# A change to a kernel

A Trainium2 kernel in raw Bass. Each change is traced through the code before it is run; then its result is given, and at the end why.

## The inputs

The reference program's inputs, by name, type and shape:

~~~text
x: float32 [8, 256, 144]
cond_1152: float32 [8, 144]
L0_cond_W_qkv: float32 [144, 432]
L0_cond_b_qkv: float32 [432]
L0_cond_W_proj: float32 [144, 144]
L0_cond_b_proj: float32 [144]
L0_cond_W_fc1: float32 [144, 576]
L0_cond_b_fc1: float32 [576]
L0_cond_W_fc2: float32 [576, 144]
L0_cond_b_fc2: float32 [144]
L0_cond_W_ada: float32 [144, 864]
L0_cond_b_ada: float32 [864]
L1_cond_P: float32 [144, 64]
L1_cond_W: float32 [2016, 144]
L1_cond_b: float32 [2016]
~~~

## The kernel

This version passes the check below. Parts that the changes do not touch are left out, as marked.

~~~python
from contextlib import ExitStack
import concourse.bass as bass
from concourse import mybir
F32 = mybir.dt.float32
BF16 = mybir.dt.bfloat16
ACT = mybir.ActivationFunctionType
ALU = mybir.AluOpType
AX = mybir.AxisListType
def cond_seq_program(nc, x, cond, w_qkv, b_qkv, w_proj, b_proj, w_fc1, b_fc1, w_fc2, b_fc2,
                     w_ada, b_ada, p_mat, w_rot, b_rot, out):
    B, L, C = x.shape
    H = 16
    D = C // H
# ... lines 14 to 16 left out
    LT = L // 128
# ... lines 18 to 23 left out
    SR = 6 * CB + 3
# ... lines 25 to 27 left out
    SQUARINGS = 14
    BP = B // 2
# ... lines 30 to 34 left out
    with ctx:
# ... lines 36 to 85 left out
        ef = sb("ef", [2 * R, BP, 2, 2 * R])
# ... lines 87 to 123 left out
        hrest = sb("hrest", [128, LT, 2, CB])
        hTa = sb("hTa", [128, 2, L])
        hTr = sb("hTr", [SR, 2, L], BF16)
# ... lines 127 to 129 left out
        qs = sb("qs", [128, 2, H, L], BF16)
        ks = sb("ks", [128, 2, H, L], BF16)
        ve = sb("ve", [128, 2, LT, H, 32])
        nm = sb("nm", [128, LT, H])
        nmb = sb("nmb", [128, LT, 2, H], BF16)
        nmT = sb("nmT", [2 * H, L], BF16)
        pex = sb("pex", [128, 4, 4, L])
        oT = sb("oT", [128, G, L])
        rden = sb("rden", [128, LT, H])
        otok = sb("otok", [128, LT, C + 1])
        oTa = sb("oTa", [128, L])
        oTb = sb("oTb", [CB + 1, L])
        res = sb("res", [128, LT, C])
# ... lines 143 to 146 left out
        x2c, osb = (late[:, at:at + 2 * LT * C].rearrange("p (s t c) -> p s t c", s=2, t=LT)
                    for at in (3 * L, 3 * L + 2 * LT * C))
        ps = [pb(f"ps{i}", [128, 512]) for i in range(2)]
        pst = [pb(f"pst{i}", [128, 4, L]) for i in range(2)]
        m6 = pb("m6", [128, 512])
        m7 = pb("m7", [128, 512])
        misc = {6: m6, 7: m7}
        S = {}
        def s(name):
# ... lines 156 to 166 stand in the diff
        class Shared:
            def __init__(self, stages, uses, first, base):
                self.where = {n: (bank, i, stages[st]) for bank, names in uses.items() for i, (n, st) in enumerate(names)}
                self.n = {bank: len(names) for bank, names in uses.items()}
# ... lines 171 to 174 left out
            def claim(self, pe, name, b):
                bank, k = self.at(name, b)
                if not (isinstance(k, int) and k == 0):
                    pe.wait_ge(s(f"bank{bank}_drained"), k)
                return misc[bank]
            def filled(self, ins, name):
                ins.then_inc(s(f"bank{self.where[name][0]}_filled"), 1)
            def skip(self, pe, name, b):
                self.claim(pe, name, b)
                pe.sem_inc(s(f"bank{self.where[name][0]}_filled"), 1)
                pe.sem_inc(s(f"bank{self.where[name][0]}_drained"), 1)
            def await_fill(self, eng, name, b):
                bank, k = self.at(name, b)
                eng.wait_ge(s(f"bank{bank}_filled"), k + 1)
                return misc[bank]
            def drained(self, ins, name):
                ins.then_inc(s(f"bank{self.where[name][0]}_drained"), 1)
            def await_drain(self, eng, name, b):
                bank, k = self.at(name, b)
                eng.wait_ge(s(f"bank{bank}_drained"), k + 1)
        def settled(eng, name):
            eng.sem_inc(s(f"{name}_passed"), 1)
        UA = Shared(A_STAGES, A_USES, A_FIRST, {6: 0, 7: 0})
        UB = Shared(B_STAGES, B_USES, B_FIRST, {bank: (A_LAST - A_FIRST + 1) * len(names) for bank, names in A_USES.items()})
        def real(b):
            return not isinstance(b, int) or 0 <= b < B
        def squares(t):
            return not isinstance(t, int) or 0 <= t < SQUARINGS // 2
        def later(b):
            return not isinstance(b, int) or b > 0
        def run(eng, first, last, lo, hi, turn):
            for t in range(first, lo):
                turn(t, t % 2)
            with eng.Fori(0, (hi - lo) // 2) as i:
                for u in range(2):
                    turn(i * 2 + (lo + u), (lo + u) % 2)
            for t in range(hi, last + 1):
                turn(t, t % 2)
# ... lines 213 to 218 stand in the diff
            return pst[e][0:R, :, :].rearrange("p (k a) l -> p k (a l)", k=2)[:, :, 0:2 * C]
        @block.sync
        def _(sp):
            sp.sem_inc(s("out_written"), 16)
# ... lines 223 to 264 left out
            def modulation(b, slot, at, n):
                if later(n):
                    sp.wait_ge(s("ms_loaded"), n * 16)
                    settled(sp, "sp")
                if not isinstance(n, int) or n >= 2:
                    sp.wait_ge(s("h_step"), n * 5 - 5)
                settled(sp, "sp")
# ... lines 272 to 279 stand in the diff
                    settled(sp, "sp")
                    sp.dma_start(qs[KS:KS + 2, (par + 1) % 2, :, :].rearrange("t h l -> t (h l)"), nmT[:, :]).then_inc(s("shift_loaded"), 16)
                if real(t + 2):
                    b = t + 2
                    UA.await_drain(sp, "qk2", b)
                    settled(sp, "sp")
                    if later(b):
# ... lines 287 to 295 left out
                    if real(t):
                        sp.wait_ge(s("exp_done"), t * 8 + 10)
                        settled(sp, "sp")
                    qkv = scr_qk.rearrange("t (k d h) n -> t k d (h n)", k=2, d=D)
                    for stack, which, runs in ((qs, 0, Q_RUNS), (ks, 1, K_RUNS)):
                        row = 0
                        for part, n, repeat in runs:
                            src = qkv[part:part + n, which]
                            if repeat > 1:
                                src = src.to_broadcast([repeat, D, H * L])
# ... lines 306 to 311 stand in the diff
                if real(t - 1):
                    sp.wait_ge(s("out_ready"), t)
                    settled(sp, "sp")
# ... lines 315 to 320 stand in the diff
        @block.gpsimd
        def _(pool):
            def zero_then_select(t, view, pattern, base, fill, name):
                nc.gpsimd.memset(t, 0.0).then_inc(s(name), 1)
# ... lines 325 to 339 left out
            nc.gpsimd.memset(otok[:, :, C:C + 1], 1.0).then_inc(s("h_one"), 1)
# ... lines 341 to 345 left out
            nc.gpsimd.memset(ve[:, :, :, :, :], 0.0).then_inc(s("ve_zeroed"), 1)
            pool.wait_ge(s("ve_zeroed"), 1)
            nc.gpsimd.memset(ve[:, :, :, :, D:D + 1], 1.0).then_inc(s("ve_zeroed"), 1)
# ... lines 349 to 352 left out
            with pool.Fori(0, R // 2) as i:
                for u in range(2):
                    done = i * 20 + 10 * u
                    def finished(ins):
                        ins.then_inc(s("sign_step"), 1)
# ... lines 358 to 379 left out
            def turn_b(t, par):
                if real(t):
                    UB.await_drain(pool, "fc2", t)
                    if not isinstance(t, int) or t >= 2:
                        pool.wait_ge(s("out_ready"), t - 1)
                    nc.gpsimd.tensor_tensor(x2c[:, par, :, :], xin[:, bass.ds(t * LT, LT), :], res[:, :, :], ALU.add).then_inc(s("x2_ready"), 1)
            run(pool, *B_TURNS, turn_b)
        @block.scalar
        def _(act):
            act.sem_inc(s("exp_done"), 2)
# ... lines 390 to 392 left out
            nc.scalar.copy(siluT_a[:, :], ps[0][:, 0:B]).then_inc(s("siluT_ready"), 1)
            nc.scalar.copy(siluT_b[:, :], ps[0][0:CB + 1, B:2 * B]).then_inc(s("siluT_ready"), 1)
            for i in range(4):
                act.wait_ge(s("wrTa_filled"), i + 1)
                nc.scalar.copy(wrT_a[:, :].rearrange("k (p r) -> k r p", r=VR)[:, 4 * i:4 * i + 4, :],
                               pst[i % 2][:, 0:2, :].rearrange("p a l -> p (a l)")[:, 0:4 * VP]
                               .rearrange("k (r p) -> k r p", p=VP)).then_inc(s("wrTa_ready"), 1)
            act.wait_ge(s("v_filled"), 1)
            for i in range(4):
                nc.scalar.copy(vsb[:, 504 * i:504 * i + 504], m6[32 * i:32 * i + B, 0:504]).then_inc(s("v_ready"), 1)
# ... lines 403 to 406 left out
            with act.Fori(0, R // 8) as i:
                for u in range(8):
                    act.wait_ge(s("elim_filled"), i * 16 + 2 * u + 2)
                    nc.scalar.copy(gm[:, R + 1:2 * R + 1], pst[1][0:R, 0, 0:R]).then_inc(s("inv_step"), 1)
            act.wait_ge(s("qn_ready"), 1)
            nc.scalar.activation(qn[:, 1:2], qn[:, 0:1], ACT.Sqrt).then_inc(s("qn_root"), 1)
# ... lines 413 to 419 stand in the diff
                u.drained(nc.scalar.copy(hTr[:, slot, :], m[0:SR, L:L + L // 2].bitcast(BF16)), "hT")
            def turn_a(t, par):
                def exps(g):
                    for mt in range(LT):
                        n = 2 * g + mt
                        act.wait_ge(s("scores_filled"), t * 8 + n + 1)
                        if mt == 0 and g >= 2:
                            UA.await_drain(act, f"oT{g - 2}", t)
                        nc.scalar.activation(pex[:, n % 4, :, :], pst[n % 2][:, :, :], ACT.Exp,
                                             scale=ATT_SCALE).then_inc(s("exp_done"), 1)
                def evac_oT(g):
                    m = UA.await_fill(act, f"oT{g}", t)
                    if g == 0 and later(t):
                        UA.await_drain(act, "tt1", t - 1)
                    UA.drained(nc.scalar.copy(oT[:, g, :], m[:, 0:L]), f"oT{g}")
                if real(t):
                    exps(0)
# ... lines 437 to 442 stand in the diff
                    evac_oT(3)
                if real(t + 2):
                    b = t + 2
                    m = UA.await_fill(act, "qk01", b)
                    if later(b):
# ... lines 448 to 451 left out
                    UA.drained(nc.scalar.copy(parts[:, 0, 0:2, :], both), "qk01")
                    m = UA.await_fill(act, "qk2", b)
                    nc.scalar.copy(qk32[:, 2, :], m[0:QC, 0:L])
                    UA.drained(nc.scalar.copy(parts[:, 0, 2, :], m[0:QC, 0:L]), "qk2")
                if real(t):
# ... lines 457 to 464 stand in the diff
            def turn_b(t, par):
                if real(t + 1):
                    b = t + 1
                    act.wait_ge(s("fc1_filled"), b + 1)
                    slot = (par + 1) % 2
                    if not isinstance(b, int) or b >= 2:
                        UB.await_drain(act, "fc2", b - 2)
                    nc.scalar.activation(gT[0:96, slot, 0:4, :], pst[slot][0:96, :, :], ACT.Gelu_apprx_tanh)
                    nc.scalar.activation(gT[0:96, slot, 4:6, :], ps[slot][0:96, :].rearrange("p (c l) -> p c l", c=2),
                                         ACT.Gelu_apprx_tanh).then_inc(s("gelu_done"), 1)
                if real(t - 1):
                    m = UB.await_fill(act, "x2T", t - 1)
                    nc.scalar.copy(x2Ta[:, :], m[:, 0:L])
                    UB.drained(nc.scalar.copy(x2Tb[:, :], m[0:CB, L:2 * L]), "x2T")
                    m = UB.await_fill(act, "z", t - 1)
                    UB.drained(nc.scalar.copy(zT[:, :], m[0:R, 0:L]), "z")
                if real(t + 2):
                    evac_hT(UB, t + 2, par)
            run(act, *B_TURNS, turn_b)
        @block.vector
        def _(dve):
            steps = [0]
            def then(ins, name="dve_step"):
                steps[0] += 1
                ins.then_inc(s("dve_step"), 1)
                dve.wait_ge(s("dve_step"), steps[0])
            dve.sem_inc(s("max_done"), 2)
            dve.wait_ge(s("wqkv_loaded"), 48)
            def by_channel(src, dst):
                for k in range(2):
                    nc.vector.tensor_copy(dst[:, C * k:C * k + C].rearrange("p (d h) -> p d h", h=H),
                                          src[:, C * k:C * k + C].rearrange("p (h d) -> p d h", d=D)).then_inc(s("wqk_ready"), 1)
# ... lines 497 to 500 left out
            nc.vector.tensor_tensor(silu[:, 0:C], csb[:, :], crec[:, :], ALU.mult).then_inc(s("silu_ready"), 1)
            for i in range(2):
                dve.wait_ge(s("ada_filled"), i + 1)
                nc.vector.tensor_copy(ada[:, 432 * i:432 * i + 432], ps[i][0:B, 0:432]).then_inc(s("ada_copied"), 1)
            dve.wait_ge(s("ada_copied"), 2)
            for i in (1, 4):
                nc.vector.tensor_scalar(ada[:, C * i:C * i + C], ada[:, C * i:C * i + C], 1.0, None, ALU.add).then_inc(s("ada_ready"), 1)
            for i in range(4):
                dve.wait_ge(s("wrTb_filled"), i + 1)
                nc.vector.tensor_copy(wrT_b[0:CB, :].rearrange("k (p r) -> k r p", r=VR)[:, 4 * i:4 * i + 4, :],
                                      ps[i % 2][0:CB, 0:4 * VP].rearrange("k (r p) -> k r p", p=VP)).then_inc(s("wrTb_ready"), 1)
            def statistics(n):
# ... lines 513 to 518 left out
                nc.vector.tensor_scalar(lnv[:, :], mv[:, :, 1], ATT_EPS, None, ALU.add).then_inc(s("lnv_ready"), 1)
# ... lines 520 to 538 left out
            nc.vector.tensor_copy(pT[:, :], pst[1][0:R, 0, 0:C]).then_inc(s("pT_ready"), 1)
            dve.wait_ge(s("ew_ready"), 3)
            then(nc.vector.reciprocal(rp[:, :], gm[0:1, 0:1]))
            nc.vector.tensor_scalar(ew[0:1, 0:R - 1], gm[0:1, 1:R], rp[0:1, 0:1], -1.0, ALU.mult, ALU.mult).then_inc(s("ew_set"), 1)
            state = pst[0][0:R, 0, 1:R + 1]
            def eliminated(i, u):
                dve.wait_ge(s("elim_filled"), i * 16 + 2 * u + 1)
                nc.vector.reciprocal(rp[:, :], state[0:1, 0:1]).then_inc(s("pivot"), 1)
# ... lines 547 to 549 left out
                nc.vector.tensor_scalar(ew[0:1, 0:R - 1], state[0:1, 1:R], rp[0:1, 0:1], -1.0, ALU.mult, ALU.mult).then_inc(s("ew_set"), 1)
# ... lines 551 to 556 left out
            nc.vector.tensor_copy(linvT[:, :], pst[1][0:R, 0, 0:R]).then_inc(s("linvT_ready"), 1)
# ... lines 558 to 560 left out
            nc.vector.tensor_reduce(qn[:, 0:1], qsq[:, :], AX.X, ALU.add).then_inc(s("qn_ready"), 1)
            dve.wait_ge(s("qn_root"), 1)
            then(nc.vector.reciprocal(qn[:, 2:3], qn[:, 1:2]))
            then(nc.vector.tensor_tensor(qn[:, 3:4], qn[:, 2:3], qn[:, 2:3], ALU.mult))
            then(nc.vector.tensor_tensor(qn[:, 4:5], qn[:, 3:4], qn[:, 0:1], ALU.mult))
            then(nc.vector.tensor_scalar(qn[:, 5:6], qn[:, 4:5], -0.5, 1.5, ALU.mult, ALU.add))
            then(nc.vector.tensor_tensor(qn[:, 6:7], qn[:, 5:6], qn[:, 2:3], ALU.mult))
            then(nc.vector.tensor_scalar(qt[0:R, :], qtu[:, :], qn[:, 6:7], None, ALU.mult))
            nc.vector.tensor_copy(qt[R:2 * R, :], qt[0:R, :]).then_inc(s("qt_ready"), 1)
            dve.wait_ge(s("q_filled"), 1)
            then(nc.vector.tensor_copy(qa[:, :], pst[1][:, 0, 0:R]))
            nc.vector.tensor_copy(qb[:, :], pst[1][0:CB, 0, R:2 * R]).then_inc(s("q_ready"), 1)
            nc.vector.tensor_scalar(q1[:, 0, 0:R], qa[0:R, :], 0.5, None, ALU.mult).then_inc(s("q_ready"), 1)
            def scaled_matrix():
# ... lines 575 to 580 left out
                then(nc.vector.tensor_tensor(q0[:, :, :], ub[:, :, :], blocks(pst[0]), ALU.subtract))
                for i in range(2):
                    nc.vector.tensor_scalar(aa[:, :, i, :], q0[:, :, :], (-1.0) ** i * 2.0 ** -SQUARINGS, None, ALU.mult).then_inc(s("aa_ready"), 1)
            def polynomial():
# ... lines 585 to 587 left out
                then(nc.vector.tensor_copy(a2[:, :, :], blocks(pst[1])))
                then(nc.vector.scalar_tensor_tensor(out=q0[:, :, :], in0=a2[:, :, :], scalar=1.0 / 24, in1=half_i[:, :, :], op0=ALU.mult, op1=ALU.add))
                for i in range(2):
                    nc.vector.scalar_tensor_tensor(out=qq[:, :, i, :], in0=aa[:, :, i, :], scalar=1.0 / 6, in1=q0[:, :, :],
                                                   op0=ALU.mult, op1=ALU.add).then_inc(s("qq_ready"), 1)
            def exponential_of_scaled():
                dve.wait_ge(s("e0_filled"), 1)
# ... lines 595 to 609 stand in the diff
                then(nc.vector.tensor_reduce(scol[:, :], sdia[:, :], AX.X, ALU.add))
                then(nc.vector.tensor_scalar(ss[0:R, :], srow[:, :], scol[:, 0:1], None, ALU.mult))
                then(nc.vector.tensor_copy(ss[R:2 * R, :], ss[0:R, :]))
                for e in range(2):
                    half = slice(R * e, R * e + R)
                    nc.vector.tensor_tensor(efs[half, :, :], ef[half, :, 1, half], ss[half, :].unsqueeze(1).to_broadcast([R, BP, R]),
                                            ALU.mult).then_inc(s("efs_ready"), 1)
# ... lines 617 to 621 left out
            def wide(v):
                return v.unsqueeze(1).to_broadcast([128, LT, C])
            def modulate(n, slot, u, b):
                dve.wait_ge(s("normed"), n + 1)
                dve.wait_ge(s("ms_loaded"), n * 16 + 16)
                nc.vector.tensor_tensor(hs[:, :, :], hb[:, :, :], wide(ms[:, slot, C:2 * C]), ALU.mult).then_inc(s("scaled"), 1)
                dve.wait_ge(s("scaled"), n + 1)
                if later(b):
                    u.await_drain(dve, "hT", b - 1)
                nc.vector.tensor_tensor(h[:, :, :], hs[:, :, :], wide(ms[:, slot, 0:C]), ALU.add).then_inc(s("h_step"), 1)
                rem = h[:, :, 128:C]
                def stacked(first, count):
                    return hr[:, :, CB * first:CB * (first + count)].rearrange("p t (i c) -> p t i c", c=CB)
                def repeated(v, count):
                    return v.unsqueeze(2).to_broadcast([128, LT, count, CB])
                dve.wait_ge(s("h_step"), n * 5 + 1)
                nc.vector.tensor_copy(stacked(0, 3), repeated(rem, 3)).then_inc(s("h_step"), 1)
                dve.wait_ge(s("h_step"), n * 5 + 2)
                nc.vector.tensor_tensor(hrest[:, :, 0, :], rem, hr[:, :, 0:CB], ALU.subtract).then_inc(s("h_step"), 1)
                dve.wait_ge(s("h_step"), n * 5 + 3)
                nc.vector.tensor_copy(stacked(3, 2), repeated(hrest[:, :, 0, :], 2)).then_inc(s("h_step"), 1)
                dve.wait_ge(s("h_step"), n * 5 + 4)
                nc.vector.tensor_tensor(hr[:, :, 5 * CB:6 * CB], hrest[:, :, 0, :], hr[:, :, 3 * CB:4 * CB], ALU.subtract).then_inc(s("h_step"), 1)
            def normalise(b, n):
                if later(n):
                    dve.wait_ge(s("scaled"), n)
                for t in range(LT):
                    i = b * LT + t
                    ins = nc.vector.tensor_scalar(hb[:, t, :], xin[:, bass.ds(i, 1), :].rearrange("p a c -> p (a c)"),
                                                  mv[:, bass.ds(i, 1), 0], rstd[:, bass.ds(i, 1)],
                                                  ALU.subtract, ALU.mult)
                ins.then_inc(s("normed"), 1)
            def gated(m, b, which):
                return nc.vector.tensor_tensor(res[:, :, :], m[:, 0:LT * C].rearrange("p (t c) -> p t c", t=LT),
                                               gates[:, which, bass.ds(b, 1), :].to_broadcast([128, LT, C]), ALU.mult)
            def turn_a(t, par):
                def maxima(us):
                    for u in us:
                        if real(t + 1):
                            k, lt = u // 2, u % 2
# ... lines 662 to 667 stand in the diff
                squared(0, 1, t)
                maxima(range(12, 16))
                if real(t + 1):
                    b = t + 1
                    dve.wait_ge(s("max_done"), b * 16 + 18)
# ... lines 673 to 682 stand in the diff
                    nc.vector.tensor_tensor(qkr[:, :, :], qk32[:, :, :], parts[:, 0, :, :], ALU.subtract).then_inc(s("rest_ready"), 1)
                    dve.wait_ge(s("rest_ready"), b + 1)
                    if later(b):
                        dve.wait_ge(s("parts_written"), b * 48)
# ... lines 687 to 709 stand in the diff
                    UA.drained(gated(m, t, 0), "proj")
# ... lines 711 to 720 stand in the diff
            dve.wait_ge(s("h_one"), 2)
            run(dve, *A_TURNS, turn_a)
            dve.wait_ge(s("x1_ready"), B + 1)
            statistics(2)
            nc.vector.memset(gT[96:97, :, :, :], 1.0).then_inc(s("gT_one"), 1)
            rotated_basis()
            def turn_b(t, par):
                if real(t + 2):
                    normalise(t + 2, t + 2 + B)
                    modulate(t + 2 + B, par, UB, t + 2)
                if real(t):
                    m = UB.await_fill(dve, "fc2", t)
                    if later(t):
                        dve.wait_ge(s("x2_ready"), t)
                    UB.drained(gated(m, t, 1), "fc2")
                if real(t - 1):
                    b = t - 1
                    m = UB.await_fill(dve, "w", b)
                    if not isinstance(t, int) or b >= 2:
                        dve.wait_ge(s("out_written"), b * 16)
                    dve.wait_ge(s("x2_ready"), b + 1)
                    slot = (par + 1) % 2
                    nc.vector.tensor_tensor(osb[:, slot, :, :], m[:, 0:LT * C].rearrange("p (t c) -> p t c", t=LT),
                                            x2c[:, slot, :, :], ALU.add).then_inc(s("out_ready"), 1)
# ... lines 745 to 748 left out
        def _(pe):
# ... lines 750 to 755 left out
            tr(ps[0][0:CB + 1, B:2 * B], silu[:, 128:C + 1], ident[0:B, 0:B]).then_inc(s("siluT_filled"), 1)
            pe.wait_ge(s("siluT_ready"), 2)
            pe.wait_ge(s("wada_loaded"), 48)
            for i in range(2):
                mm(ps[i][0:B, 0:432], siluT_a[:, :], wada_a[:, 432 * i:432 * i + 432], start=True, stop=False)
                mm(ps[i][0:B, 0:432], siluT_b[:, :], wada_b[:, 432 * i:432 * i + 432], start=False, stop=True).then_inc(s("ada_filled"), 1)
# ... lines 762 to 782 left out
            tr(pst[1][0:R, 0, 0:128], pa[:, :], ident[:, :])
            tr(pst[1][0:R, 0, 128:C], pbm[:, :], ident[0:CB, 0:CB])
            mm(pst[0][0:R, 0, 0:R], pa[:, :], pa[:, :], start=True, stop=False)
            mm(pst[0][0:R, 0, 0:R], pbm[:, :], pbm[:, :], start=False, stop=True).then_inc(s("gram_filled"), 1)
            pe.wait_ge(s("pT_ready"), 1)
            with pe.Fori(0, R // 8) as i:
                for u in range(8):
                    pe.wait_ge(s("ew_set"), i * 8 + u + 1)
                    settled(pe, "pe")
                    mm(pst[0][0:R, 0, 0:R + 1], ew[:, :], gm[:, 0:R + 1], start=True, stop=True).then_inc(s("elim_filled"), 1)
                    pe.wait_ge(s("inv_step"), i * 8 + u + 1)
                    settled(pe, "pe")
                    mm(pst[1][0:R, 0, 0:R], ew[:, :], gm[:, R + 1:2 * R + 1], start=True, stop=True).then_inc(s("elim_filled"), 1)
            pe.wait_ge(s("inv_step"), R + 1)
            tr(pst[1][0:R, 0, 0:R], gm[:, R + 1:2 * R + 1], ident[0:R, 0:R]).then_inc(s("linvT_filled"), 1)
            pe.wait_ge(s("linvT_ready"), 1)
            mm(pst[0][0:R, 0, 0:C], linvT[:, :], pT[:, :], start=True, stop=True).then_inc(s("qtu_filled"), 1)
            pe.wait_ge(s("qt_ready"), 1)
            tr(pst[1][:, 0, 0:R], qt[0:R, 0:128], ident[0:R, 0:R])
            tr(pst[1][0:CB, 0, R:2 * R], qt[0:R, 128:C], ident[0:R, 0:R]).then_inc(s("q_filled"), 1)
            def transpose_upper():
                pe.wait_ge(s("ub_ready"), 2)
                for p in range(BP):
                    last = tr(blocks(pst[0])[:, p, :], ub[:, p, :], ident[:, :])
                last.then_inc(s("upT_filled"), 1)
            def square_matrix():
                pe.wait_ge(s("aa_ready"), 2)
                for p in range(BP):
                    last = mm(blocks(pst[1])[:, p, :], aa[:, p, 1, :], aa[:, p, 0, :], start=True, stop=True)
                last.then_inc(s("a2_filled"), 1)
            def times_square():
                pe.wait_ge(s("qq_ready"), 2)
                o = pst[0][:, :, :].rearrange("p a (e n) -> p a e n", e=2)
                for p in range(BP):
                    for e in range(2):
                        last = mm(o[:, p, e, :], a2[:, p, :], qq[:, p, e, :], start=True, stop=True)
                last.then_inc(s("e0_filled"), 1)
            def rotate_basis():
                pe.wait_ge(s("efs_ready"), 2)
# ... lines 822 to 827 left out
            def two_chunks(m, src):
                for lt in range(LT):
                    tr(m[:, 128 * lt:128 * lt + 128], src[:, lt, 0:128], ident[:, :])
                    k = src.shape[2] - 128
                    last = tr(m[0:k, L + 128 * lt:L + 128 * lt + 128], src[:, lt, 128:128 + k], ident[:, :])
                return last
            def project(o, a, b, wa, wb):
                mm(o, a, wa, start=True, stop=False)
                return mm(o, b, wb, start=False, stop=True)
            def transpose_h(u, b, n):
                pe.wait_ge(s("h_step"), n * 5 + 5)
                m = u.claim(pe, "hT", b)
                for lt in range(LT):
                    tr(m[:, 128 * lt:128 * lt + 128], h[:, lt, 0:128], ident[:, :])
                    last = tr(m[0:SR, L + 64 * lt:L + 64 * lt + 64].bitcast(BF16), hr[:, lt, :], identb[:, :])
                u.filled(last, "hT")
# ... lines 844 to 848 left out
            def turn_a(t, par):
                def use(name, b, make):
                    if real(b):
                        make(b)
                    else:
                        UA.skip(pe, name, b)
                def qk(name, chunks):
                    def make(b):
                        UA.await_drain(pe, "hT", b)
                        m = UA.claim(pe, name, b)
                        for c in chunks:
                            cols = slice(QC * c, QC * c + QC)
                            last = project(m[0:QC, (c % 2) * L:(c % 2) * L + L], wqk_a[:, cols], wqk_r[:, cols],
                                           hTa[:, par, :], hTr[:, par, :])
                        UA.filled(last, name)
                    use(name, t + 2, make)
                def by_token(lt):
                    def make(b):
                        UA.await_drain(pe, "oT3", b)
                        m = UA.claim(pe, f"tt{lt}", b)
                        for g in range(G):
                            last = tr(m[:, 128 * g:128 * g + 128], oT[:, g, 128 * lt:128 * lt + 128], ident[:, :])
                        UA.filled(last, f"tt{lt}")
                    use(f"tt{lt}", t, make)
                def max_scores(us):
                    if not real(t + 1):
                        return
                    slot = (par + 1) % 2
                    if us[0] == 0:
                        pe.wait_ge(s("stacks_loaded"), (t + 1) * 96 + 96)
# ... lines 879 to 896 stand in the diff
                    UA.filled(two_chunks(m, otok), "oc")
                def projection(b):
                    UA.await_drain(pe, "oc", b)
                    m = UA.claim(pe, "proj", b)
                    for lt in range(LT):
                        rows = slice(128 * lt, 128 * lt + 128)
                        last = project(m[:, C * lt:C * lt + C], oTa[:, rows], oTb[:, rows], wp_a[:, :], wp_b[:, :])
                    UA.filled(last, "proj")
                def scores(g):
                    if not real(t):
# ... lines 907 to 912 stand in the diff
                        n = 2 * g + mt
                        pe.wait_ge(s("exp_done"), t * 8 + n + 1)
                        for j in range(4):
                            last = mm(pst[n % 2][:, j, :], ks[0:KS + 2, par, 4 * g + j, 128 * mt:128 * mt + 128],
                                      qs[0:KS + 2, par, 4 * g + j, :], start=True, stop=True)
                        last.then_inc(s("scores_filled"), 1)
                def weighted(g):
                    def make(b):
                        m = UA.claim(pe, f"oT{g}", b)
                        for mt in range(LT):
                            pe.wait_ge(s("exp_done"), b * 8 + 2 * g + mt + 3)
                            for j in range(4):
                                last = mm(m[32 * j:32 * j + 32, 0:L], ve[:, par, mt, 4 * g + j, :], pex[:, (2 * g + mt) % 4, j, :],
                                          start=(mt == 0), stop=(mt == LT - 1))
                        UA.filled(last, f"oT{g}")
                    use(f"oT{g}", t, make)
                def shift(b):
                    pe.wait_ge(s("shift_ready"), b + 1)
                    m = UA.claim(pe, "nmT", b)
                    for lt in range(LT):
# ... lines 933 to 959 stand in the diff
                weighted(0)
                max_scores(range(2, 4))
# ... lines 962 to 967 stand in the diff
                max_scores(range(8, 10))
                weighted(2)
                max_scores(range(10, 12))
                square(0, 1)
                weighted(3)
                max_scores(range(12, 14))
# ... lines 974 to 988 stand in the diff
            pe.wait_ge(s("exp_done"), 8 * B + 2)
            rotate_basis()
            def turn_b(t, par):
                def use(name, b, make):
                    if real(b):
                        make(b)
                    else:
                        UB.skip(pe, name, b)
                def up_projection():
                    b, slot = t + 1, (par + 1) % 2
                    if not real(b):
                        return
                    UB.await_drain(pe, "hT", b)
                    if not isinstance(b, int) or b >= 2:
                        pe.wait_ge(s("gelu_done"), b - 1)
                    for c in range(FC):
                        o = pst[slot][0:96, c, :] if c < 4 else ps[slot][0:96, L * (c - 4):L * (c - 4) + L]
                        cols = slice(96 * c, 96 * c + 96)
                        last = project(o, wfc1_a[:, cols], wfc1_r[:, cols], hTa[:, slot, :], hTr[:, slot, :])
                    last.then_inc(s("fc1_filled"), 1)
                def x2_channels(b):
                    pe.wait_ge(s("x2_ready"), b + 1)
                    m = UB.claim(pe, "x2T", b)
                    UB.filled(two_chunks(m, x2c[:, (par + 1) % 2, :, :]), "x2T")
                def down_projection(b):
                    pe.wait_ge(s("gelu_done"), b + 1)
                    m = UB.claim(pe, "fc2", b)
                    for lt in range(LT):
                        for c in range(FC):
                            k = 97 if c == FC - 1 else 96
                            last = mm(m[:, C * lt:C * lt + C], gT[0:k, par, c, 128 * lt:128 * lt + 128], wfc2[0:k, c, :],
                                      start=(c == 0), stop=(c == FC - 1))
                    UB.filled(last, "fc2")
                def coordinates(b):
                    UB.await_drain(pe, "x2T", b)
                    m = UB.claim(pe, "z", b)
                    UB.filled(project(m[0:R, 0:L], qa[:, :], qb[:, :], x2Ta[:, :], x2Tb[:, :]), "z")
                def rotation(b):
                    UB.await_drain(pe, "z", b)
# ... lines 1028 to 1060 left out
~~~

## The check

Each version is built for the chip and then run in the instruction-level simulator with its race detector on. The run must end, and the outputs must be finite and agree with the reference within bounds. A version can fail by a data race, a semaphore race, a deadlock, NaN or inf, wrong values, a read of memory that it has not written, or a refusal by the build. The simulator fills memory that was never written with NaN and refuses most reads of bytes that still belong to an earlier tile.

## Change 1, to the kernel above

~~~diff
--- before.py
+++ after.py
@@ -156,11 +156,10 @@
             if name not in S:
                 S[name] = sem(name)
             return S[name]
-        A_STAGES = {"X": 0, "P": 0, "S": 0, "M": 1, "F": 2, "N": 3}
-        A_USES = {6: [("sq00", "S"), ("sq01", "S"), ("qk01", "F"), ("nmT", "M"), ("tt0", "P"), ("sq10", "S"), ("oc", "P"),
-                      ("hT", "N"), ("sq11", "S")],
-                  7: [("oT0", "X"), ("oT1", "X"), ("oT2", "X"), ("oT3", "X"), ("qk2", "F"), ("tt1", "P"), ("v", "F"), ("proj", "P")]}
-        A_FIRST, A_LAST = -3, B - 1
+        A_STAGES = {"X": 0, "P": 0, "S": 0, "M": 1, "F": 2, "N": 2}
+        A_USES = {6: [("sq00", "S"), ("hT", "N"), ("sq01", "S"), ("qk01", "F"), ("nmT", "M"), ("tt0", "P"), ("oc", "P")],
+                  7: [("oT0", "X"), ("oT1", "X"), ("oT2", "X"), ("oT3", "X"), ("qk2", "F"), ("tt1", "P"), ("proj", "P")]}
+        A_FIRST, A_LAST = -2, B - 1
         B_STAGES = {"R": -1, "D": 0, "U": 1, "N": 2}
         B_USES = {6: [("x2T", "R"), ("hT", "N"), ("w", "R")], 7: [("fc2", "D"), ("z", "R")]}
         B_FIRST, B_LAST = -2, B
@@ -213,6 +212,7 @@
         A_TURNS = (A_FIRST, A_LAST, 1, 5)
         B_TURNS = (B_FIRST, B_LAST, 1, 5)
         block = ctx.enter_context(nc.Block())
+        values_psum = pst[0][:, 0:2, :].rearrange("p a l -> p (a l)")[:, 0:LT * C]
         def blocks(bank):
             return bank[:, 0:2, :].rearrange("p a (b n) -> p (a b) n", n=2 * R)
         def rotated(e):
@@ -272,8 +272,6 @@
                 sp.dma_start(ms[:, slot, :], scr_ada[bass.ds(b, 1), at:at + 2 * C].rearrange("a n -> (a n)").partition_broadcast(128)
                              ).then_inc(s("ms_loaded"), 16)
             def turn_a(t, par):
-                if real(t + 3):
-                    modulation(t + 3, (par + 1) % 2, 0, t + 3)
                 if real(t + 1):
                     b = t + 1
                     UA.await_drain(sp, "nmT", b)
@@ -306,6 +304,8 @@
                             rows = D * n * repeat
                             sp.dma_start(stack[row:row + rows, par, :, :].rearrange("p h l -> p (h l)"), src).then_inc(s("stacks_loaded"), 16)
                             row += rows
+                if real(t + 3):
+                    modulation(t + 3, (par + 1) % 2, 0, t + 3)
             def turn_b(t, par):
                 if real(t + 2):
                     modulation(t + 2, par, 3 * C, t + 2 + B)
@@ -315,6 +315,7 @@
                     if not isinstance(t, int) or t >= 2:
                         sp.wait_ge(s("out_written"), t * 16)
                     sp.dma_start(out[bass.ds(t - 1, 1)].rearrange("a (t p) c -> p (a t) c", p=128), osb[:, (par + 1) % 2, :, :]).then_inc(s("out_written"), 16)
+            modulation(0, 0, 0, 0)
             run(sp, *A_TURNS, turn_a)
             run(sp, *B_TURNS, turn_b)
             sp.wait_ge(s("out_written"), 16 * B + 16)
@@ -413,7 +414,7 @@
             def evac_hT(u, b, slot):
                 m = u.await_fill(act, "hT", b)
                 if u is UA and (not isinstance(b, int) or b >= 2):
-                    UA.await_drain(act, "v", b - 2)
+                    act.wait_ge(s("values_filled"), b - 1)
                 if u is UB and (not isinstance(b, int) or b >= 2):
                     act.wait_ge(s("fc1_filled"), b - 1)
                 nc.scalar.copy(hTa[:, slot, :], m[:, 0:L])
@@ -437,6 +438,9 @@
                     exps(1)
                     evac_oT(0)
                     exps(2)
+                if real(t + 2):
+                    evac_hT(UA, t + 2, par)
+                if real(t):
                     evac_oT(1)
                     exps(3)
                     evac_oT(2)
@@ -457,8 +461,6 @@
                     m = UA.await_fill(act, "oc", t)
                     nc.scalar.copy(oTa[:, :], m[:, 0:L])
                     UA.drained(nc.scalar.copy(oTb[:, :], m[0:CB + 1, L:2 * L]), "oc")
-                if real(t + 3):
-                    evac_hT(UA, t + 3, (par + 1) % 2)
             run(act, *A_TURNS, turn_a)
             act.wait_ge(s("lnv_ready"), 2)
             nc.scalar.activation(lns[:, :], lnv[:, :], ACT.Sqrt).then_inc(s("lns_ready"), 1)
@@ -595,15 +597,23 @@
                 nc.vector.tensor_tensor(ef[:, :, :, :].rearrange("p b e n -> p (b e n)"), pst[0][:, :, :].rearrange("p a l -> p (a l)"),
                                         aa[:, :, :, :].rearrange("p b e n -> p (b e n)"), ALU.add).then_inc(s("ef_ready"), 1)
             def squared(level, i, t):
-                if squares(t):
-                    name = f"sq{level}{i}"
-                    m = UA.await_fill(dve, name, t)
-                    e = ef[:, 2 * i:2 * i + 2, :, :].rearrange("p b e n -> p (b e n)")
-                    UA.drained(nc.vector.scalar_tensor_tensor(out=e, in0=e, scalar=2.0, in1=m[:, :], op0=ALU.mult, op1=ALU.add), name)
+                if not squares(t):
+                    return
+                if level == 0:
+                    m = UA.await_fill(dve, f"sq0{i}", t)
+                else:
+                    m = ps[i]
+                    dve.wait_ge(s(f"sq1{i}_filled"), t + 1)
+                e = ef[:, 2 * i:2 * i + 2, :, :].rearrange("p b e n -> p (b e n)")
+                ins = nc.vector.scalar_tensor_tensor(out=e, in0=e, scalar=2.0, in1=m[:, :], op0=ALU.mult, op1=ALU.add)
+                if level == 0:
+                    UA.drained(ins, f"sq0{i}")
+                else:
+                    ins.then_inc(s(f"sq1{i}_drained"), 1)
             def rotated_basis():
                 dve.wait_ge(s("pivot_kept"), R)
                 for i in range(2):
-                    UA.await_drain(dve, f"sq1{i}", SQUARINGS // 2 - 1)
+                    dve.wait_ge(s(f"sq1{i}_drained"), SQUARINGS // 2)
                 then(nc.vector.tensor_scalar(sdia[:, :], pm[:, :], 0.0, 2.0, ALU.is_lt, ALU.mult))
                 then(nc.vector.tensor_scalar(srow[:, :], sdia[:, :], 1.0, None, ALU.subtract))
                 then(nc.vector.tensor_tensor(sdia[:, :], srow[:, :], ident[0:R, 0:R], ALU.mult))
@@ -662,6 +672,11 @@
                             dve.wait_ge(s("max_filled"), (t + 1) * 16 + u + 1)
                             nc.vector.tensor_reduce(nm[:, lt, 2 * k:2 * k + 2], ps[u % 2][:, :].rearrange("p (h l) -> p h l", h=2),
                                                     AX.X, ALU.max, negate=True).then_inc(s("max_done"), 1)
+                if isinstance(t, int) and t in (-2, -1):
+                    (scaled_matrix if t == -2 else polynomial)()
+                if real(t + 2):
+                    normalise(t + 2, t + 2)
+                    modulate(t + 2, par, UA, t + 2)
                 maxima(range(0, 6))
                 squared(0, 0, t)
                 maxima(range(6, 12))
@@ -673,10 +688,21 @@
                     nc.vector.tensor_copy(nmb[:, :, 0, :], nm[:, :, :]).then_inc(s("shift_high"), 1)
                     dve.wait_ge(s("shift_high"), b + 1)
                     nc.vector.tensor_tensor(nmb[:, :, 1, :], nm[:, :, :], nmb[:, :, 0, :], ALU.subtract).then_inc(s("shift_ready"), 1)
+                squared(1, 0, t)
+                if real(t + 1):
+                    b = t + 1
                     m = UA.await_fill(dve, "nmT", b)
                     if later(b):
                         dve.wait_ge(s("shift_loaded"), b * 16)
                     UA.drained(nc.vector.tensor_copy(nmT[:, :], m[0:2 * H, 0:L // 2].bitcast(BF16)), "nmT")
+                if real(t):
+                    for lt in range(LT):
+                        m = UA.await_fill(dve, f"tt{lt}", t)
+                        mh = m[:, :].rearrange("p (h e) -> p h e", e=32)
+                        nc.vector.reciprocal(rden[:, lt, :], mh[:, :, D]).then_inc(s("rden_ready"), 1)
+                        dve.wait_ge(s("rden_ready"), t * LT + lt + 1)
+                        UA.drained(nc.vector.tensor_tensor(otok[:, lt, 0:C].rearrange("p (h d) -> p h d", d=D), mh[:, :, 0:D],
+                                                           rden[:, lt, :].unsqueeze(2).to_broadcast([128, H, D]), ALU.mult), f"tt{lt}")
                 if real(t + 2):
                     b = t + 2
                     UA.await_drain(dve, "qk2", b)
@@ -687,23 +713,12 @@
                     nc.vector.tensor_copy(parts[:, 1, :, :], qkr[:, :, :]).then_inc(s("mid_ready"), 1)
                     dve.wait_ge(s("mid_ready"), b + 1)
                     nc.vector.tensor_tensor(parts[:, 2, :, :], qkr[:, :, :], parts[:, 1, :, :], ALU.subtract).then_inc(s("low_ready"), 1)
-                if real(t):
-                    for lt in range(LT):
-                        m = UA.await_fill(dve, f"tt{lt}", t)
-                        mh = m[:, :].rearrange("p (h e) -> p h e", e=32)
-                        nc.vector.reciprocal(rden[:, lt, :], mh[:, :, D]).then_inc(s("rden_ready"), 1)
-                        dve.wait_ge(s("rden_ready"), t * LT + lt + 1)
-                        UA.drained(nc.vector.tensor_tensor(otok[:, lt, 0:C].rearrange("p (h d) -> p h d", d=D), mh[:, :, 0:D],
-                                                           rden[:, lt, :].unsqueeze(2).to_broadcast([128, H, D]), ALU.mult), f"tt{lt}")
-                squared(1, 0, t)
+                squared(1, 1, t)
                 if real(t + 2):
-                    m = UA.await_fill(dve, "v", t + 2)
+                    dve.wait_ge(s("values_filled"), t + 3)
                     if real(t):
                         UA.await_drain(dve, "oT3", t)
-                    UA.drained(nc.vector.tensor_copy(ve[:, par, :, :, 0:D], m[:, 0:LT * C].rearrange("p (t h d) -> p t h d", t=LT, d=D)), "v")
-                if real(t + 3):
-                    normalise(t + 3, t + 3)
-                    modulate(t + 3, (par + 1) % 2, UA, t + 3)
+                    nc.vector.tensor_copy(ve[:, par, :, :, 0:D], values_psum.rearrange("p (t h d) -> p t h d", t=LT, d=D)).then_inc(s("values_used"), 1)
                 if real(t):
                     m = UA.await_fill(dve, "proj", t)
                     dve.wait_ge(s("x1_ready"), t + 1)
@@ -711,10 +726,8 @@
                     UA.await_drain(dve, "proj", t)
                     xb = xin[:, bass.ds(t * LT, LT), :]
                     nc.vector.tensor_tensor(xb, xb, res[:, :, :], ALU.add).then_inc(s("x1_ready"), 1)
-                squared(1, 1, t)
-                for turn, step in ((-3, scaled_matrix), (-2, polynomial), (-1, exponential_of_scaled)):
-                    if isinstance(t, int) and t == turn:
-                        step()
+                if isinstance(t, int) and t == -1:
+                    exponential_of_scaled()
             dve.sem_inc(s("x1_ready"), 1)
             dve.wait_ge(s("gates_loaded"), 32)
             dve.wait_ge(s("ve_zeroed"), 2)
@@ -879,18 +892,21 @@
                     for u in us:
                         k, lt = u // 2, u % 2
                         pe.wait_ge(s("max_done"), (t + 1) * 16 + u + 1)
+                        if u < 2 and later(t) and squares(t - 1):
+                            pe.wait_ge(s(f"sq1{u}_drained"), t)
                         for i in range(2):
                             hd = 2 * k + i
                             last = mm(ps[u % 2][:, L * i:L * i + L], qs[0:KS, slot, hd, 128 * lt:128 * lt + 128],
                                       ks[0:KS, slot, hd, :], start=True, stop=True)
                         last.then_inc(s("max_filled"), 1)
                 def values(b):
-                    m = UA.claim(pe, "v", b)
+                    if real(t):
+                        pe.wait_ge(s("exp_done"), t * 8 + 9)
                     for lt in range(LT):
                         rows = slice(128 * lt, 128 * lt + 128)
-                        last = project(m[:, C * lt:C * lt + C], hTa[:, par, rows], hTr[:, par, rows],
+                        last = project(values_psum[:, C * lt:C * lt + C], hTa[:, par, rows], hTr[:, par, rows],
                                        wqkv_a[:, 2 * C:3 * C], wqkv_r[:, 2 * C:3 * C])
-                    UA.filled(last, "v")
+                    last.then_inc(s("values_filled"), 1)
                 def channels(b):
                     UA.await_drain(pe, "tt1", b)
                     m = UA.claim(pe, "oc", b)
@@ -907,6 +923,8 @@
                         return
                     if g == 0:
                         pe.wait_ge(s("shift_loaded"), t * 16 + 16)
+                        if real(t + 1):
+                            pe.wait_ge(s("values_used"), t + 2)
                         if not later(t):
                             pe.wait_ge(s("ef_ready"), 1)
                     for mt in range(LT):
@@ -933,27 +951,32 @@
                         last = tr(m[0:2 * H, 64 * lt:64 * lt + 64].bitcast(BF16), nmb[:, lt, :, :].rearrange("p a h -> p (a h)"), identb[:, :])
                     UA.filled(last, "nmT")
                 def square(level, i):
-                    name = f"sq{level}{i}"
                     if not squares(t):
-                        UA.skip(pe, name, t)
+                        if level == 0:
+                            UA.skip(pe, f"sq0{i}", t)
                         return
                     if level == 1:
                         UA.await_drain(pe, f"sq0{i}", t)
-                    elif later(t):
-                        UA.await_drain(pe, f"sq1{i}", t - 1)
+                        pe.wait_ge(s("max_done"), (t + 1) * 16 + 17 + i)
+                        m = ps[i]
                     else:
-                        pe.wait_ge(s("ef_ready"), 1)
-                    m = UA.claim(pe, name, t)
+                        if later(t):
+                            pe.wait_ge(s(f"sq1{i}_drained"), t)
+                        else:
+                            pe.wait_ge(s("ef_ready"), 1)
+                        m = UA.claim(pe, f"sq0{i}", t)
                     o = m[:, :].rearrange("p (b e n) -> p b e n", b=2, e=2)
                     for b in range(2):
                         for e in range(2):
                             last = mm(o[:, b, e, :], ef[:, 2 * i + b, 1 - e, :], ef[:, 2 * i + b, e, :], start=True, stop=True)
-                    UA.filled(last, name)
+                    if level == 0:
+                        UA.filled(last, f"sq0{i}")
+                    else:
+                        last.then_inc(s(f"sq1{i}_filled"), 1)
                 def next_hT(b):
                     transpose_h(UA, b, b)
-                for turn, step in ((-3, transpose_upper), (-2, square_matrix), (-1, times_square)):
-                    if isinstance(t, int) and t == turn:
-                        step()
+                if isinstance(t, int) and t == -2:
+                    transpose_upper()
                 scores(0)
                 scores(1)
                 max_scores(range(0, 2))
@@ -962,6 +985,7 @@
                 scores(2)
                 max_scores(range(4, 6))
                 square(0, 0)
+                use("hT", t + 2, next_hT)
                 weighted(1)
                 max_scores(range(6, 8))
                 scores(3)
@@ -974,15 +998,17 @@
                 qk("qk01", (0, 1))
                 max_scores(range(14, 16))
                 qk("qk2", (2,))
+                square(1, 0)
                 use("nmT", t + 1, shift)
+                square(1, 1)
                 by_token(0)
                 by_token(1)
-                square(1, 0)
-                use("v", t + 2, values)
+                if real(t + 2):
+                    values(t + 2)
                 use("oc", t, channels)
                 use("proj", t, projection)
-                use("hT", t + 3, next_hT)
-                square(1, 1)
+                if isinstance(t, int) and t in (-2, -1):
+                    (square_matrix if t == -2 else times_square)()
             run(pe, *A_TURNS, turn_a)
             pe.wait_ge(s("mlp_loaded"), 80)
             pe.wait_ge(s("gT_one"), 1)
~~~

### Trace

1. The diff, hunk by hunk.
 - Tables: bank 6 becomes sq00, hT, sq01, qk01, nmT, tt0, oc. Bank 7 becomes oT0 to oT3, qk2, tt1, proj. hT moves to stage 2, A_FIRST to -2; "v", sq10 and sq11 leave the shared banks.
 - `values_psum`: a view of `pst[0][:, 0:2, :]`, first LT*C columns.
 - SP: `modulation(t + 3)` moves to the end of turn_a, and `modulation(0, 0, 0, 0)` comes before the run.
 - ACT: evac_hT waits on `values_filled`. It moves between exps(2) and evac_oT(1), for t + 2.
 - DVE: `squared` at level 1 reads ps[i] under `sq1{i}_filled`/`sq1{i}_drained`, and rotated_basis waits on the latter.
 - DVE turn: scaled_matrix (t=-2) and polynomial (t=-1) go first, then normalise/modulate t + 2. The tt evacuation precedes the parts, the values copy reads values_psum and raises `values_used`, and exponential_of_scaled is last at t=-1.
 - PE: max_scores, values, scores and square get new waits. hT is issued after square(0, 0). transpose_upper is first at t=-2; square_matrix (t=-2) and times_square (t=-1) are last.

2. Sizes. `ada` halves of 432 give 6C = 864, so C = 144 and CB = 16. `sq` output `[128, 512]` as (b e n) gives 2R = 128. pst[0] viewed as `p a (e n)` gives L = 256, LT = 2. A pst tile is 4*256*4 = 4096 bytes, two PSUM banks. values_psum is 288 fp32 columns, inside the first bank. Each 144-column matmul stays in one bank, which is legal for PE and readable by VectorE.

3. Does bank order match PE issue order? Per turn PE issues square(0,0), hT, square(0,1), qk01, nmT, tt0, oc on bank 6, and weighted 0 to 3, qk2, tt1, proj on bank 7. Both match the lists. Level-0 squares outside range still call `UA.skip`, and level-1 ones return, having no entry. The counts hold.

4. Does turn -2 start? PE `transpose_upper` waits `ub_ready` 2, and the subtract in DVE scaled_matrix follows it (part of its body is left out). DVE then runs modulate(0), needing `ms_loaded` 16 from SP's call before the run, slot 0 = par. h_step reaches 5, PE hT(0) proceeds, and ACT evacuates with no `b >= 2` wait. qk01, qk2 and values(0) follow, then square_matrix waits `aa_ready` 2, already given. No cycle appears.

5. Does values(0) overwrite upT in pst[0] too early? DVE reads it in `then(... q0 ... blocks(pst[0]), ALU.subtract)`, which waits for its own completion before modulate(0). PE passed `h_step` 5 before values(0). Ordered.

6. Does values(1) at t=-1 overwrite values(0)? `if real(t)` is false, so values itself waits on nothing. PE did pass `h_step` 10 for hT(1), raised by DVE in turn -1 after the values(0) copy, on a queue the Trainium skill calls strict FIFO for VectorE. That path carries order.

7. What follows values(1) on PE at t=-1? `use("oc", t, channels)` and `use("proj", t, projection)` with t=-1 are not real, so both are skips. Then comes `times_square`. Its only wait is `pe.wait_ge(s("qq_ready"), 2)`, and it writes `o = pst[0][:, :, :]` for every p and e, all 1024 columns.

8. Is qq_ready late enough to matter? polynomial now runs first in DVE turn -1: `(scaled_matrix if t == -2 else polynomial)()`. So qq_ready is 2 before modulate(1), far ahead of the values copy. It orders nothing after that copy.

9. Could the skips order it? The oc skip claims bank 6: earlier uses must be drained, the last real one being nmT(0), drained by DVE's copy to nmT. The proj skip claims bank 7, whose last real use is qk2(1), drained by ACT. On DVE, the values copy stands after both: nmT, then the parts (which await qk2 and run several subtracts and copies), then `dve.wait_ge(s("values_filled"), t + 3)` = 2, then `nc.vector.tensor_copy(ve[:, par, ...], values_psum...)`. Neither drain implies that copy has run.

10. So at t=-1 the copy reads pst[0] columns 0 to 287 after values_filled 2, while PE goes on to write columns 0 to 1023 with start=True. `values_used` is awaited only in `scores(0)`, `if real(t + 1): pe.wait_ge(s("values_used"), t + 2)`, first at t=0, after times_square. DVE's read and PE's write meet in the same bank and quadrants. The Trainium skill's PSUM page names exactly this pair, a TensorE write and a VectorE read on one bank × quadrant, as a collision to be guarded by semaphore. If PE wins, ve slot 1 would also hold values of the exponential.

11. Did the old text have this overlap? There "v" lived in a misc bank, so times_square met no values. The new placement creates it.

12. Remaining places. scores(0) at t=0 waits `values_used` 2, at t=6 8; at t=7 none, since values(8) does not exist. values(2) at t=0 waits exp_done 9: 2 initial plus seven exps, so n=6, the last even one, has read pst[0]. Closed.

13. Square at level 1, t=0: max_done 33 + i. The total after u=14 of batch 1 is 2 + 16 + 15 = 33, so ps[0] is free; u=15 gives 34 for ps[1]. Next turn u<2 waits `sq1{u}_drained` 1. Closed by those lines.

14. ACT order at t=0: exps(2) precedes evac_hT(2), and PE issues scores(2) before hT and weighted(1). PE's weighted(1) follows hT without needing ACT's evac on bank 7. No cycle. The hTa slot reuse waits `values_filled` b - 1, after both qk projections in PE order.

15. SP modulation(t + 3) waits h_step (t + 2)*5, met by modulate(t + 1); slot (par + 1) % 2 agrees with modulate's par one turn later. Closed.

16. Weighing. No deadlock shows before turn -1 ends, and operands are legal. The unguarded overwrite of values(1) by times_square exists on every run, since no wait links the copy to that write. Wrong values would be a consequence, but the race detector should report the conflict first. The forecast is a data race on pst[0] at t=-1.

Verdict before the run: it fails with a data race (chance of passing: 5 in 100).

### Result

The version failed with a data race.

~~~text
PsumBankConflict: PSUM bank conflict (core 0): DVE READ(pst0) and the earlier PE WRITE(pst0) both use PSUM bank 2, partitions 0-31, and nothing orders them: the earlier instruction is PE instruction #256 and engine DVE is only synchronized with PE instructions through #252.
Prior Instruction I-3005 :  PE Matmult out=[dt.float32@pst0_set+384:[[1024, 128], [1, 128]]] in=[dt.float32@qq_set+384:[[1024, 128], [1, 128]], dt.float32@a2_set+128:[[512, 128], [1, 128]]] start_tensor_calc=True stop_tensor_calc=True tile_size=(128, 128) tile_position=(0, 0) 
Current Instruction I-1616 : DVE TensorCopy wait:S[values_filled]>=2 out=[dt.float32@ve_set+1024:[[2048, 128], [32, 32], [1, 9]]] in=[dt.float32@pst0_set:[[1024, 128], [1, 288]]]  update:S[values_used]++1
~~~

## Trying a fix

Steps 7 to 10 found this: DVE's copy, I-1616 with `values_filled` >= 2, reads bank 2 through `values_psum`, while `times_square` (I-3005, PE #256) writes pst0 there, DVE being synchronized only through #252. The PE write must wait for `values_used` 2.

~~~diff
--- before.py
+++ after.py
@@ -826,4 +826,5 @@
             def times_square():
                 pe.wait_ge(s("qq_ready"), 2)
+                pe.wait_ge(s("values_used"), 2)
                 o = pst[0][:, :, :].rearrange("p a (e n) -> p a e n", e=2)
                 for p in range(BP):
~~~

The second `values_used` increment belongs to the copy of values(1), so the wait puts every write of `times_square` after that read. No cycle follows: the copy needs only PE work issued earlier in turn -1, and `exponential_of_scaled` stands after it on DVE. The third increment needs values(2), issued by PE after this wait, so the count is safe. What remains is a fault in turns 0 to 7 that this one hid. Chance of passing: 85 in 100.

The patched version passed the check.

The run confirms in the simulator, not on a chip, that this wait removes the race. It cures the fault: `times_square` no longer overlaps the values copy, and nothing of the change is undone. The forecast's "the copy needs only PE work issued earlier in turn -1" is false: DVE also awaits ACT's drain of "qk2" first. Its conclusion that no cycle follows stands, as the run ended. The feared fault in turns 0 to 7 did not show.

## Why change 1 failed

The Trainium skill's PSUM page gives the deciding rule: two engines on one bank and quadrant must be ordered, even at disjoint columns. Before the change the values used shared bank 7 under "v", away from `pst[0]`. By that page a chip could be harmed too, with a collision error and wrong reads where the accesses overlap; the first three blocks also overwrite the values if they land before the copy.

The trace in hindsight. Steps 7 to 10 decided it, and they hold.

Step 14 is false in "without needing ACT's evac on bank 7": `weighted(1)` does `UA.claim(pe, "oT1", b)`, which needs oT0 drained, and ACT does that in `evac_oT(0)`. Its conclusion stands, since `evac_oT(0)` precedes `exps(2)` and `evac_hT`.

Steps 3 and 9 rest on counts from `at`, whose body is left out. The patched version's pass settles in the simulator the doubts closed in steps 12 to 15.

To carry over. When a result moves into a PSUM tile that other code already writes, list every other access to that tile in the prologue turns as well as the steady loop, and see that a wait, or a chain of waits and queue order, orders each against the write and the read of the result. Compare by bank and quadrant, not by column.
